# A change to a kernel

A Trainium2 kernel in raw Bass. Each change is traced through the code before it is run; then its result is given, and at the end why.

## The inputs

From the reference program:

~~~python
kernel_name = 'mk_gnn_preln_d1_gnn_r8_d8cb73'
_drawn_inputs = setup_inputs
def setup_inputs(seed: int=0):
    np.random.seed(seed)
    _w = jnp.asarray
    def _rec_inputs():
        import jax
        import jax.numpy as jnp
        _gk = jax.random.key(seed)
        x = -0.0001006 + 1 * jax.random.normal(jax.random.fold_in(_gk, 1), (12500, 48), jnp.float32)
        src = jax.random.randint(jax.random.fold_in(_gk, 2), (400000,), 0, 12500, jnp.int32)
        dst = jnp.minimum((12500 * jax.random.uniform(jax.random.fold_in(_gk, 3), (400000,)) ** 2.0).astype(jnp.int32), 99999)
        _o = jnp.argsort(dst, stable=True)
        src = src[_o]
        dst = dst[_o]
        edge_attr_32 = 0.000189758 + 1.00013 * jax.random.normal(jax.random.fold_in(_gk, 11), (400000, 32), jnp.float32)
        return (x, src, dst, edge_attr_32)
    x, src, dst, edge_attr_32 = _rec_inputs()
    def _L0_gnn_setup():
        import jax, jax.numpy as jnp
        import numpy as np
        N_NODES = 12500
        key = jax.random.key(seed)
        k1, k2, k3, k4, k5, k6 = jax.random.split(key, 6)
        node_dim, edge_dim, hidden = (48, 32, 128)
        E = 200000
        x = jax.random.normal(k1, (N_NODES, node_dim), dtype=jnp.float32)
        edge_index = jax.random.randint(k2, (2, E), 0, N_NODES, dtype=jnp.int64)
        edge_attr = jax.random.normal(k3, (E, edge_dim), dtype=jnp.float32)
        in_dim = 2 * node_dim + edge_dim
        s1 = 1.0 / np.sqrt(in_dim)
        s2 = 1.0 / np.sqrt(hidden)
        W1 = jax.random.uniform(k4, (in_dim, hidden), minval=-s1, maxval=s1, dtype=jnp.float32)
        b1 = jax.random.uniform(k5, (hidden,), minval=-s1, maxval=s1, dtype=jnp.float32)
        W2 = jax.random.uniform(k6, (hidden, node_dim), minval=-s2, maxval=s2, dtype=jnp.float32)
        b2 = jnp.zeros((node_dim,), dtype=jnp.float32)
        return {'x': x, 'edge_index': edge_index, 'edge_attr': edge_attr, 'W1': W1, 'b1': b1, 'W2': W2, 'b2': b2}
    _L0_gnn_all = _L0_gnn_setup()
    _L0_gnn_in = {k: v for k, v in _L0_gnn_all.items() if k in ('W1', 'b1', 'W2', 'b2')}
    del _L0_gnn_all
    return {'x': x, 'src': src, 'dst': dst, 'edge_attr_32': edge_attr_32, 'L0_gnn_W1': _L0_gnn_in['W1'], 'L0_gnn_b1': _L0_gnn_in['b1'], 'L0_gnn_W2': _L0_gnn_in['W2'], 'L0_gnn_b2': _L0_gnn_in['b2']}
def setup_inputs(seed=0):
    import zlib
    import numpy as np
    out = dict(_drawn_inputs(seed))
    spreads = {'L0_gnn_b2': (0.0, 0.1)}
    factors = {}
    for name, (base, spread) in spreads.items():
        noise = np.random.default_rng([zlib.crc32(name.encode()), seed]).standard_normal(out[name].shape)
        drawn = base * np.exp(spread * noise) if base else spread * noise
        out[name] = jnp.asarray(drawn.astype(out[name].dtype))
    for name, factor in factors.items():
        out[name] = (out[name] * factor).astype(out[name].dtype)
    return out
~~~

## The kernel

This version passes the check below. Parts that the changes do not touch are left out, as marked.

~~~python
from contextlib import ExitStack
import concourse.bass as bass
from concourse import mybir
F32 = mybir.dt.float32
I32 = mybir.dt.int32
F32R = mybir.dt.float32r
ALU = mybir.AluOpType
ACT = mybir.ActivationFunctionType
AX = mybir.AxisListType
ds = bass.ds
P = 128
BANK = 512
TILES = 4
SLOTS = 4
WIN = 48
EPS = 1e-5
PAD_NODE = 64
PERIOD = 8
# ... lines 19 to 26 left out
HT_SLOTS = 4
EARLY = 16
# ... lines 29 to 34 stand in the diff
ROUND_TILES = sum(STEP_TILES)
LEAD_TILES = LEAD // ROUND * ROUND_TILES
# ... lines 37 to 39 left out
EXTRA = 2
# ... lines 41 to 44 left out
def gnn(nc, x_rows, x_main, x_last, x_t, src_t, src_p, dst_t, dst_n, edge_t, w1, b1, w2, b2, out_t):
    feat, n_nodes = x_t.shape
    edge_feat, edge_cols = edge_t.shape
    hidden = w1.shape[1]
# ... lines 49 to 54 left out
    items = cycles - 1
    fetched = LEAD + cycles * PERIOD + EXTRA
# ... lines 57 to 68 left out
    e_row = 64
# ... lines 70 to 84 left out
    a_table = nc.dram_tensor("a_table", [padded, hidden], F32).ap()
    b_table = nc.dram_tensor("b_table", [padded, hidden], F32).ap()
# ... lines 87 to 90 left out
    with ctx:
        def sb(name, shape, dt=F32):
            return ctx.enter_context(nc.sbuf_tensor(name, shape, dt))
        def sem(name):
            return ctx.enter_context(nc.semaphore(name))
# ... lines 96 to 99 left out
        gath = sb("gath", [P, SLOTS, TILES, hidden])
        lhs = sb("lhs", [k_rows, SLOTS, e_cols])
# ... lines 102 to 110 stand in the diff
        h_tab = sb("h_tab", [P, BLOCKS * PARTS, words], F32R)
        early_c = sb("early_c", [P, EARLY_C, feat])
# ... lines 113 to 116 left out
        rhs_p = sb("rhs_p", [P, hidden])
# ... lines 118 to 123 left out
        stat = sb("stat", [P, 5, chunk_tiles])
        ident_r = sb("ident_r", [P, P], F32R)
# ... lines 126 to 133 stand in the diff
        iota_part = sb("iota_part", [P, 1])
        base_f = sb("base_f", [1, groups])
# ... lines 136 to 141 left out
        gen_idx = sb("gen_idx", [P, 2], I32)
        gen_dst = sb("gen_dst", [P, 2])
# ... lines 144 to 149 stand in the diff
        win_at = 2 * half_stage
        slot_cols = [STEP_TILES[u % ROUND] * P for u in range(SLOTS)]
        slot_at = [win_at + sum(slot_cols[0:u]) for u in range(SLOTS)]
        dst_bc = [nodes[e_row:e_row + WIN, slot_at[u]:slot_at[u] + slot_cols[u]] for u in range(SLOTS)]
        first_at = win_at + sum(slot_cols)
        first_node = nodes[e_row:e_row + WIN, first_at:first_at + groups]
# ... lines 156 to 159 left out
        gath_cols = gath[:].rearrange("p s t h -> p (s t h)")
        early_b = gath_cols[:, SLOTS * e_cols - EARLY_B * feat:SLOTS * e_cols].rearrange("p (t f) -> p t f", f=feat)
        assert EARLY_B * feat <= e_cols
        pack_low = (key_sb[:, 0:2, :].rearrange("p a c -> p (a c)")[:, 0:chunk_tiles * whole],
                    onehot[:].rearrange("p s t w -> p (s t w)")[:, 0:chunk_tiles * whole])
# ... lines 165 to 197 left out
        gen_z = gath[:, 0, 0, :]
        gen_b = gath[:, 1, 0, :]
        gen_a = gath[:, 2, 0, :]
        gen_zt = gath[:, 3, 0, :]
        ps = ctx.enter_context(nc.psum_tensor("ps", [P, 8, BANK], F32))
# ... lines 203 to 212 stand in the diff
        iota_ps = ps[:, 7, 0:WIN]
        key_iota_ps = ps[:, 7, WIN:WIN + BLOCKS]
# ... lines 215 to 218 left out
        w_in, we_in, w2_in = sem("w_in"), sem("we_in"), sem("w2_in")
        dst_in, dst_nat_in, src_in = sem("dst_in"), sem("dst_nat_in"), sem("src_in")
        dst_float, dst_row_stored = sem("dst_float"), sem("dst_row_stored")
# ... lines 222 to 228 stand in the diff
        stat_step, var_ready, std_ready, rstd_ready = sem("stat_step"), sem("var_ready"), sem("std_ready"), sem("rstd_ready")
# ... lines 230 to 238 left out
        summed, sums_copied, b2_ready = sem("summed"), sem("sums_copied"), sem("b2_ready")
        folded, out_added = sem("folded"), sem("out_added")
# ... lines 241 to 243 left out
        g_prod, g_msg, g_hot, g_sum, g_acc = sem("g_prod"), sem("g_msg"), sem("g_hot"), sem("g_sum"), sem("g_acc")
# ... lines 245 to 259 left out
        waited = sem("waited")
# ... lines 261 to 305 left out
        def p_group(c, it):
            return EARLY + LEAD + PERIOD + (c + it) * (PERIOD + 1)
        def place_p(c, it):
            return 2 * c + 1 + 2 * it if c < EARLY else c + EARLY + it
        def place_e(c, it):
            return 2 * c + 2 * it
        block = ctx.enter_context(nc.Block())
        @block.sync
        def _(sp):
# ... lines 315 to 329 left out
            for s in range(SLOTS):
                sp.dma_start(rhs[e_row:k_rows, s, :], w1[2 * feat:2 * feat + edge_feat, :]).then_inc(we_in, 16)
# ... lines 332 to 339 stand in the diff
                    sp.wait_ge(z_ready, s - SLOTS + 1)
                cols = step_tiles(k) * P
                sp.dma_start(dst_bc[u], dst_flat[:, ds(tile_of(k, it) * P, cols)].partition_broadcast(WIN)
                             ).then_inc(dst_loaded[u], 16)
                sp.dma_start(lhs[e_row:k_rows, u, 0:cols], edge_t[:, ds(tile_of(k, it) * P, cols)]).then_inc(loaded[u], 16)
            def load_key(c, it, first=False):
# ... lines 346 to 348 left out
                sp.dma_start(p_key, key_flat[:, ds(n * e_cols, e_cols)].partition_broadcast(P)).then_inc(p_key_in, 16)
            for c in range(chunks):
# ... lines 351 to 353 left out
                if c == 3:
                    sp.wait_ge(base_stored, 16)
                    sp.dma_start(base_bc, base_row.partition_broadcast(P)).then_inc(base_spread, 16)
# ... lines 357 to 365 left out
                if c == 5:
                    sp.dma_start(out_sb[:, win_at:bc_at], x_t[:, win_at:bc_at]).then_inc(xt_in, 16)
# ... lines 368 to 377 left out
            def load_a(k, it):
                g, u = group_of(k, it), k % SLOTS
                base = sp.value_load(base_i[0:1, ds(g, 1)], min_val=0, max_val=n_nodes - WIN)
                sp.dma_start(rhs[0:WIN, u, :], a_table[ds(base, WIN), :]).then_inc(loaded[u], 16)
            def store_front(k):
                part = slice(k * front_piece, (k + 1) * front_piece)
                if k == 0:
                    sp.wait_ge(settled_ready, 1)
                    sp.wait_ge(out_added, fetched - late)
                    sp.wait_ge(p_out_added, place_p(items - 1, 0))
                front_settled = sp.value_load(settled[0:1, 0:1], min_val=0, max_val=1)
                with sp.If(front_settled > 0):
                    sp.dma_start(out_t[:, part], out_sb[:, part]).then_inc(out_stored, 16)
                with sp.Else():
                    sp.nop()
            def load_tail(g, tile, place, first=False):
                if not first:
                    sp.wait_ge(p_z_ready, place)
                sp.dma_start(p_dst_bc, dst_flat[:, ds(tile * P, e_cols)].partition_broadcast(WIN)).then_inc(p_dst_in, 16)
                sp.dma_start(p_lhs[feat:e_row, :], edge_t[0:edge_feat // 2, ds(tile * P, e_cols)]).then_inc(p_loaded, 16)
# ... lines 398 to 400 left out
                sp.dma_start(rhs_p[e_row:e_row + WIN, :], a_table[ds(base, WIN), :]).then_inc(p_loaded, 16)
# ... lines 402 to 438 left out
            with sp.If(outside > 0):
                sp.wait_ge(out_added, fetched)
                sp.wait_ge(p_out_added, items + EARLY)
                def load_tile(t):
                    sp.dma_start(gen_idx[:, 0:1], src_t[:, ds(t, 1)], allow_slow_non_contiguous=True).then_inc(g_idx_in, 16)
                    sp.dma_start(gen_idx[:, 1:2], dst_t[:, ds(t, 1)], allow_slow_non_contiguous=True).then_inc(g_idx_in, 16)
                    sp.dma_start(lhs[e_row:k_rows, 1, 0:P], edge_t[:, ds(t * P, P)]).then_inc(g_e_in, 16)
                load_tile(0)
                with sp.Fori(1, true_tiles) as t:
                    sp.wait_ge(g_acc, t * rounds)
                    sp.sem_inc(waited)
                    load_tile(t)
                sp.wait_ge(g_acc, true_tiles * rounds)
            with sp.Else():
                sp.wait_ge(out_added, fetched)
                sp.wait_ge(p_out_added, items + EARLY)
            sp.dma_start(out_t[:, front:n_nodes], out_sb[:, front:n_nodes]).then_inc(out_stored, 16)
# ... lines 456 to 464 left out
        def _(pool):
# ... lines 466 to 468 left out
            nc.gpsimd.affine_select(out=ident[:], in_=ident[:], compare_op=ALU.not_equal, fill=1.0, base=0,
                                    pattern=[[-1, P]], channel_multiplier=1).then_inc(ident_ready, 1)
# ... lines 471 to 487 left out
            def gather_group(k, it):
                s, u = it * PERIOD + k, k % SLOTS
                pool.wait_ge(idx_ready, s + 1)
                pool.sem_inc(waited)
# ... lines 492 to 510 left out
            with pool.If(outside > 0):
                pool.wait_ge(summed, fetched)
                with pool.Fori(0, true_tiles) as t:
                    pool.wait_ge(g_idx_in, 32 * (t + 1))
                    pool.sem_inc(waited)
# ... lines 516 to 522 left out
        def _(act):
# ... lines 524 to 526 left out
            def keep_hi(c):
# ... lines 528 to 530 left out
                nc.scalar.copy(h_pair[:, c % 2, :, 0:feat], x_sb[:, c * chunk_tiles:(c + 1) * chunk_tiles, :]).then_inc(hi_ready, 1)
# ... lines 532 to 537 left out
            def take_ht(n):
# ... lines 539 to 541 left out
                nc.scalar.copy(h_t[0:2 * feat, n % HT_SLOTS, :], ps_ht[:, n % 2, :]).then_inc(ht_ready, 1)
# ... lines 543 to 550 left out
            act.wait_ge(ident_ready, 1)
            nc.scalar.copy(ident_r[:], ident[:]).then_inc(ident_copied, 1)
            root(0)
            act.wait_ge(w_in, 80)
            nc.scalar.copy(w_ab[:, 0, :, :], w_raw[:]).then_inc(w_hi_ready, 1)
            keep_hi(0)
            take_ht(0)
            for c in range(chunks):
                for u in range(units):
# ... lines 560 to 568 left out
                    if c == chunks - 1 and u == 0:
                        act.wait_ge(src_in, 32)
                        for s in range(SLOTS):
                            nc.scalar.copy(idx[:, s, 0:step_tiles(s)], src_sb[:, ds(tile_of(s, 0), step_tiles(s))]
                                           ).then_inc(idx_ready, 1)
            act.wait_ge(iota_ready, 4)
            nc.scalar.copy(iota_ps, iota_gen[:, 0:WIN]).then_inc(iota_copied, 1)
            nc.scalar.copy(key_iota_ps, key_iota[:]).then_inc(iota_copied, 1)
            act.wait_ge(w2_in, 32)
# ... lines 578 to 582 left out
            act.wait_ge(rel_ready, kinds)
            act.wait_ge(first_ready, 1)
            def take_idx(k, it):
                s, u, n = it * PERIOD + k, k % SLOTS, step_tiles(k)
                act.wait_ge(summed, s - SLOTS + 1)
                nc.scalar.copy(idx[:, u, 0:n], src_sb[:, ds(tile_of(k, it), n)]).then_inc(idx_ready, 1)
# ... lines 589 to 610 stand in the diff
                act.wait_ge(p_run_done, n * runs + r + 1)
                act.wait_ge(p_mask_ready, n + 1)
                if q == 0 and (t >= 2 or c):
                    act.wait_ge(p_h_ready, n * TILES + t - 1)
                act.sem_inc(waited)
                for j in range(RUN_PARTS[q]):
                    at_j = RUN_PARTS[0] * q + j
                    m = nc.scalar.activation(p_sel[:, t % 2, :, at_j], ps_run[:, q, j * words:(j + 1) * words], ACT.Copy,
                                             scale=p_mask[:, at_j, t:t + 1])
                m.then_inc(p_picked, 1)
            def keep_tail_h(place):
                act.wait_ge(p_dst_hot_t, place + 1)
                act.wait_ge(p_turned, place + 1)
                nc.scalar.copy(p_lhs[0:feat, :], ps_p[0:feat, :]).then_inc(p_lhs_ready, 1)
            def keep_early(c, it):
                if c:
                    act.wait_ge(p_turned, place_e(c - 1, it) + 1)
                else:
                    act.wait_ge(early_ready, 3)
                nc.scalar.copy(early_now[:], early_h[:, ds(it * TILES + c * TILES, TILES), :]).then_inc(early_kept, 1)
            def rectify_tail(place, first=False):
                if not first:
                    act.wait_ge(p_folded, place)
                act.sem_inc(waited)
                nc.scalar.activation(p_b2_deg[e_row:e_row + WIN, :], b2_bc[e_row:e_row + WIN, :], ACT.Copy,
                                     scale=p_deg[e_row:e_row + WIN, :]).then_inc(p_b2_ready, 1)
                act.wait_ge(p_z_ready, place + 1)
                nc.scalar.activation(p_r, ps_p.rearrange("p (t h) -> p t h", t=TILES), ACT.Relu).then_inc(p_r_ready, 1)
            def cycle(c, it, first=False, final=False):
                for j in range(PERIOD + EXTRA if final else PERIOD):
# ... lines 641 to 645 left out
                        rectify(k - 3, it)
                    if j == 0 and not first:
# ... lines 648 to 659 stand in the diff
                        rectify_tail(place_e(c - 1, it), c == 1)
                    if j == 4 and not first:
                        keep_tail_h(place_p(c - 1, it))
# ... lines 663 to 670 left out
                    if j == 6 and not first:
                        rectify_tail(place_p(c - 1, it))
# ... lines 673 to 681 left out
            act.dma_start(out_sb[:, bc_at:n_nodes], x_t[:, bc_at:n_nodes]).then_inc(xt_in, 16)
# ... lines 683 to 690 left out
            cycle(cycles - 1, 0, final=True)
# ... lines 692 to 701 stand in the diff
                with act.Fori(0, true_tiles) as t:
# ... lines 703 to 705 left out
                    nc.scalar.copy(gen_zt, ps[:, 1, 0:P]).then_inc(g_rt, 1)
# ... lines 707 to 709 left out
        def _(dve):
            def stats(c, between=None, aside=None):
                xc = x_sb[:, c * chunk_tiles:(c + 1) * chunk_tiles, :]
                nc.vector.tensor_reduce(stat[:, 0, :], xc, AX.X, ALU.add).then_inc(stat_step, 1)
# ... lines 714 to 716 left out
                nc.vector.scalar_tensor_tensor(
                    xc, stat[:, 0, :].unsqueeze(2).to_broadcast([P, chunk_tiles, feat]), -1.0 / feat, xc,
                    ALU.mult, ALU.add).then_inc(stat_step, 1)
# ... lines 720 to 723 left out
                nc.vector.tensor_reduce(stat[:, 1, :], sq, AX.X, ALU.add).then_inc(stat_step, 1)
# ... lines 725 to 767 left out
            def early_stats(q):
# ... lines 769 to 772 left out
                nc.vector.tensor_reduce(early_stat[:, 0, part], xc, AX.X, ALU.add).then_inc(early_step, 1)
                dve.wait_ge(early_step, 4 * q + 1)
                nc.vector.scalar_tensor_tensor(
                    xc, early_stat[:, 0, part].unsqueeze(2).to_broadcast([P, count, feat]), -1.0 / feat, xc,
                    ALU.mult, ALU.add).then_inc(early_step, 1)
# ... lines 778 to 780 left out
                nc.vector.tensor_reduce(early_stat[:, 1, part], sq, AX.X, ALU.add).then_inc(early_step, 1)
                dve.wait_ge(early_step, 4 * q + 4)
                nc.vector.tensor_scalar(early_stat[:, 2, part], early_stat[:, 1, part], 1.0 / feat, EPS, ALU.mult, ALU.add
# ... lines 784 to 786 left out
            nc.vector.memset(lhs[0:e_row, :, :], 0.0).then_inc(ones_ready, 1)
# ... lines 788 to 792 left out
                                    ).then_inc(w_lo_ready, 1)
# ... lines 794 to 806 stand in the diff
            dve.wait_ge(x_rest, 16)
            dve.wait_ge(x_tail, 16)
            def find_bases():
                dve.wait_ge(dst_in, 16)
                for tiles, bases in zip(by_kind(dst_sb[0:1, :]), bases_by_kind(base_f[:])):
                    nc.vector.tensor_scalar(bases, tiles[..., 0], float(n_nodes - WIN), None, ALU.min).then_inc(base_step, 1)
# ... lines 813 to 817 left out
            def split_keys():
                dve.wait_ge(src_in, 32)
                src_f, part_f, key_f = key_sb[:, 0, :].bitcast(I32), key_sb[:, 1, :], key_sb[:, 2, :]
                nc.vector.tensor_scalar(part_f, src_f, 1.0 / span, 0.25 / span - 0.5, ALU.mult, ALU.add).then_inc(key_step, 1)
                dve.wait_ge(key_step, 1)
                nc.vector.tensor_scalar(part_f, part_f, float(3 << 22), None, ALU.add).then_inc(key_step, 1)
# ... lines 824 to 826 left out
                nc.vector.scalar_tensor_tensor(key_f, part_f, -float(span), src_f, ALU.mult, ALU.add).then_inc(key_step, 1)
            def find_rel():
# ... lines 829 to 833 left out
                for rel, tiles, bases in zip(by_kind(dst_rel[:]), by_kind(dst_sb[:]), bases_by_kind(base_bc)):
                    nc.vector.tensor_tensor(rel, tiles, bases.unsqueeze(len(tiles.shape) - 1).to_broadcast(tiles.shape),
                                            ALU.subtract).then_inc(rel_ready, 1)
# ... lines 837 to 843 left out
            def sum_inside():
                dve.wait_ge(inside_step, 2 * COUNT_PIECES)
                nc.vector.tensor_reduce(covered[:], counted[:], AX.X, ALU.add).then_inc(inside_step, 1)
# ... lines 847 to 871 left out
            def write_early():
# ... lines 873 to 875 left out
                dve.wait_ge(rel_ready, kinds)
# ... lines 877 to 891 left out
            def make_hot(k, it):
                s, u, n = it * PERIOD + k, k % SLOTS, step_tiles(k)
                if k >= SLOTS:
                    dve.wait_ge(summed, s - SLOTS + 1)
# ... lines 896 to 899 left out
            def make_hot_t(k, it):
# ... lines 901 to 903 left out
                if k >= SLOTS:
                    dve.wait_ge(z_ready, s - SLOTS + 1)
                    dve.wait_ge(b2_ready, s - SLOTS + 1)
                cols = step_tiles(k) * P
                nc.vector.tensor_scalar(lhs[0:WIN, u, 0:cols], dst_bc[u], first_node[:, ds(g, 1)], None,
                                        ALU.is_equal, ALU.add, accum_out=deg[:, u:u + 1]).then_inc(hott_ready, 1)
            def add_z(k, it):
# ... lines 911 to 914 left out
                z = gath[:, u, 0:n, :].rearrange("p t h -> p (t h)")
                nc.vector.tensor_tensor(z, ps_z[:, k % 2, 0:n * P], z, ALU.add).then_inc(z_added, 1)
# ... lines 917 to 923 stand in the diff
                    dve.wait_ge(p_out_added, after_p + 1)
# ... lines 925 to 931 stand in the diff
                if t == 0:
# ... lines 933 to 940 left out
            def part_masks(c, it):
# ... lines 942 to 944 left out
                nc.vector.tensor_tensor(
                    p_above, src_sb[:, ds(p_tile(c, it), TILES)].unsqueeze(1).to_broadcast([P, PARTS + 1, TILES]),
# ... lines 947 to 959 left out
            def unpack_words(c, it):
# ... lines 961 to 964 left out
                if c:
                    dve.wait_ge(p_turned, place_p(c - 1, it) + 1)
# ... lines 967 to 982 left out
            def dst_hot_tail(tile, place, first=False):
                if not first:
                    dve.wait_ge(p_summed, place)
# ... lines 986 to 989 left out
            def dst_hot_t_tail(g, place, first=False):
                dve.wait_ge(p_dst_in, 16 * (place + 1))
                dve.wait_ge(p_loaded, 48 * (place + 1))
                if not first:
                    dve.wait_ge(p_z_ready, place)
                    dve.wait_ge(p_b2_ready, place)
# ... lines 996 to 998 left out
            def add_out_tail(g, place, it, k):
                base = dve.value_load(base_i[0:1, ds(g, 1)], min_val=0, max_val=n_nodes - WIN)
                dve.wait_ge(p_folded, place + 1)
                dve.wait_ge(out_added, it * PERIOD + k + 1)
                nc.vector.tensor_tensor(out_sb[:, ds(base, WIN)], ps_out_p, out_sb[:, ds(base, WIN)], ALU.add
                                        ).then_inc(p_out_added, 1)
            def cycle(c, it, first=False, final=False, more=True):
                for j in range(PERIOD + EXTRA if final else PERIOD):
# ... lines 1007 to 1016 left out
                    if j == 3 and not first:
                        dst_hot_t_tail(p_group(c - 1, it), place_p(c - 1, it))
# ... lines 1019 to 1022 left out
                    if j == 0 and 0 < c <= EARLY:
                        dst_hot_tail((c - 1 + it) * TILES, place_e(c - 1, it), c == 1)
                    if j == 4 and not first:
                        dst_hot_tail(p_tile(c - 1, it), place_p(c - 1, it))
# ... lines 1027 to 1030 left out
                    if j == 7 and more:
                        key_hot(0, c + 1, it)
# ... lines 1033 to 1039 stand in the diff
                        if ends_e and j == 5:
# ... lines 1041 to 1053 stand in the diff
                        part_masks(c, it)
                    if first and j == 4:
# ... lines 1056 to 1075 left out
            dve.wait_ge(rel_ready, kinds)
# ... lines 1077 to 1093 left out
            cycle(cycles - 2, 0, more=False)
            cycle(cycles - 1, 0, final=True, more=False)
# ... lines 1096 to 1104 stand in the diff
                dve.wait_ge(iota_ready, 6)
                with dve.Fori(0, true_tiles) as t:
                    dve.wait_ge(g_idx_in, 32 * (t + 1))
                    nc.vector.tensor_scalar(gen_dst[:, 0:1], dst_rel[:, ds(t, 1)], 0.0, None, ALU.is_ge).then_inc(g_step, 1)
                    dve.wait_ge(g_step, 6 * t + 1)
                    nc.vector.scalar_tensor_tensor(gen_dst[:, 1:2], dst_rel[:, ds(t, 1)], float(WIN), gen_dst[:, 0:1],
                                                   ALU.is_lt, ALU.mult).then_inc(g_step, 1)
                    dve.wait_ge(g_step, 6 * t + 2)
                    nc.vector.tensor_scalar(gen_dst[:, 0:1], gen_dst[:, 1:2], -1.0, 1.0, ALU.mult, ALU.add
                                            ).then_inc(g_step, 1)
                    dve.wait_ge(g_step, 6 * t + 3)
                    nc.vector.scalar_tensor_tensor(gen_dst[:, 1:2], gen_idx[:, 1:2], 1.0, gen_dst[:, 0:1],
                                                   ALU.add, ALU.mult).then_inc(g_step, 1)
                    dve.wait_ge(g_step, 6 * t + 4)
                    nc.vector.scalar_tensor_tensor(gen_rel[:], gen_dst[:, 1:2].to_broadcast([P, gen_k]), -1.0,
                                                   gen_off[:], ALU.add, ALU.subtract)
                    dve.wait_ge(g_gathered, 32 * (t + 1))
                    dve.wait_ge(g_z, t + 1)
                    nc.vector.tensor_tensor(gen_z, ps[:, 0, 0:hidden], gen_b, ALU.add).then_inc(g_step, 1)
# ... lines 1124 to 1130 stand in the diff
                        k = t * rounds + r
                        nc.vector.tensor_tensor(gen_oh[:], iota_gen[:].unsqueeze(1).to_broadcast([P, gen_k, gen_cols]),
# ... lines 1133 to 1137 left out
                        part = out_sb[:, ds(r * (gen_k * gen_cols), gen_k * gen_cols)].rearrange(
                            "p (k n) -> p k n", k=gen_k)
                        nc.vector.tensor_tensor(part, ps[0:feat, 3:3 + gen_k, 0:gen_cols], part, ALU.add).then_inc(g_acc, 1)
# ... lines 1141 to 1144 left out
        def _(pe):
            def turn_h(n):
# ... lines 1147 to 1150 left out
                for j in range(2):
                    mm = nc.tensor.matmul(ps_ht[:, n % 2, j * P:(j + 1) * P],
                                          h_pair[:, n // units % 2, 2 * (n % units) + j, :], ident_r[:],
                                          start=True, stop=True)
                mm.then_inc(h_turned, 1)
            def products(n):
# ... lines 1157 to 1159 left out
                for j in range(2):
                    for w in range(2):
                        mm = nc.tensor.matmul(ps_ab[:, n % 4, j, :],
                                              h_t[:, n % HT_SLOTS, j * P:(j + 1) * P],
                                              w_ab[:, w, :, :].rearrange("p t h -> p (t h)"), start=(w == 0), stop=(w == 1))
                mm.then_inc(prod_ready, 1)
# ... lines 1166 to 1176 left out
            pe.wait_ge(w2_in, 32)
            pe.wait_ge(ab_ready, chunks * units)
            def make_z(k, it):
# ... lines 1180 to 1183 left out
                for t in range(step_tiles(k)):
                    mm = nc.tensor.matmul(ps_z[:, k % 2, t * P:(t + 1) * P], lhs[:, u, t * P:(t + 1) * P],
                                          rhs[:, u, :], start=True, stop=True)
                mm.then_inc(z_ready, 1)
            def make_sums(k, it):
                s, u = it * PERIOD + k, k % SLOTS
                pe.wait_ge(r_ready, s + 1)
                for t in range(step_tiles(k)):
# ... lines 1192 to 1202 stand in the diff
                    pe.wait_ge(p_picked, n * runs + r - 1)
                for i in range(BLOCKS):
                    first, m = i + RUN_PARTS[0] * BLOCKS * q, RUN_PARTS[q]
                    mm = nc.tensor.matmul(
# ... lines 1207 to 1209 left out
                mm.then_inc(p_run_done, 1)
            def turn_p(c, it):
                pe.wait_ge(p_unpacked, 2 * (c + it + 1))
                pe.sem_inc(waited)
                for t in range(TILES):
                    mm = nc.tensor.transpose(ps_p[0:feat, t * P:(t + 1) * P], p_h[:, t, :], ident[:])
                mm.then_inc(p_turned, 1)
            def turn_e(c, it):
                pe.wait_ge(early_kept, c + it + 1)
                pe.sem_inc(waited)
                for t in range(TILES):
                    mm = nc.tensor.transpose(ps_p[0:feat, t * P:(t + 1) * P], early_now[:, t, :], ident[:])
                mm.then_inc(p_turned, 1)
            def make_z_tail(place):
                pe.wait_ge(p_lhs_ready, place + 1)
                for t in range(TILES):
                    mm = nc.tensor.matmul(ps_p[:, t * P:(t + 1) * P], p_lhs[:, t * P:(t + 1) * P], rhs_p[:],
                                          start=True, stop=True)
                mm.then_inc(p_z_ready, 1)
            def make_sums_tail(place):
                pe.wait_ge(p_r_ready, place + 1)
                pe.wait_ge(p_dst_hot, place + 1)
                for t in range(TILES):
                    mm = nc.tensor.matmul(ps_sum_p, p_r[:, t, :], p_onehot[:, t, :], start=(t == 0), stop=(t == TILES - 1))
                mm.then_inc(p_summed, 1)
# ... lines 1235 to 1241 stand in the diff
                pe.wait_ge(inside_step, 2 * COUNT_PIECES + 1)
                pe.wait_ge(p_picked, items * runs)
                nc.tensor.matmul(ps_cov, covered[:], ones_col[:], start=True, stop=True).then_inc(cov_summed, 1)
            def cycle(c, it, first=False, final=False):
                ends_e = 0 < c <= EARLY
                for j in range(PERIOD + EXTRA if final else PERIOD):
# ... lines 1248 to 1250 left out
                    if j == 3 and ends_e:
                        make_sums_tail(place_e(c - 1, it))
                    if j == 3 and not first:
                        turn_p(c - 1, it)
                    if j == 1 and ends_e:
                        make_z_tail(place_e(c - 1, it))
                    if j == 5 and not first:
                        make_z_tail(place_p(c - 1, it))
                    if j == 7 and not first:
                        make_sums_tail(place_p(c - 1, it))
                    if j == 7 and c < EARLY:
# ... lines 1262 to 1268 stand in the diff
                    if j == 0 and c > 1:
# ... lines 1270 to 1276 stand in the diff
            make_z(2, 0)
# ... lines 1278 to 1289 left out
            for k in range(fetched, fetched + 3):
# ... lines 1291 to 1298 stand in the diff
            outside = pe.value_load(flag[0:1, 0:1], min_val=0, max_val=n_edges)
            with pe.If(outside > 0):
                pe.wait_ge(out_added, fetched)
                pe.wait_ge(p_out_added, items + EARLY)
                with pe.Fori(0, true_tiles) as t:
                    pe.wait_ge(g_e_in, 16 * (t + 1))
                    pe.sem_inc(waited)
                    nc.tensor.matmul(ps[:, 0, 0:hidden], lhs[e_row:k_rows, 1, 0:P], rhs[e_row:k_rows, 0, :],
                                     start=True, stop=True).then_inc(g_z, 1)
# ... lines 1308 to 1314 stand in the diff
                        pe.wait_ge(g_hot, t * rounds + r + 1)
                        for k in range(gen_k):
                            mm = nc.tensor.matmul(ps[0:feat, 3 + k, 0:gen_cols], gen_msg[:], gen_oh[:, k, :].bitcast(F32),
                                                  start=True, stop=True)
                        mm.then_inc(g_sum, 1)
            with pe.Else():
                pe.nop()
_INS = ["x_rows", "x_main", "x_last", "x_t", "src_t", "src_p", "dst_t", "dst_n", "edge_t", "w1", "b1", "w2", "b2"]
def layouts(x, src, dst, edge, w1, b1, w2, b2):
# ... lines 1324 to 1351 left out
~~~

## The check

Each version is built for the chip and then run in the instruction-level simulator with its race detector on. The run must end, and the outputs must be finite and agree with the reference within bounds. A version can fail by a data race, a semaphore race, a deadlock, NaN or inf, wrong values, a read of memory that it has not written, or a refusal by the build. The simulator fills memory that was never written with NaN and refuses most reads of bytes that still belong to an earlier tile.

## Change 1, to the kernel above

~~~diff
--- before.py
+++ after.py
@@ -29,6 +29,7 @@
 EARLY_A = 32
 EARLY_B = 8
 EARLY_C = 24
+FOLD = 4
 LEAD = 4
 STEP_TILES = (3, 3)
 ROUND = len(STEP_TILES)
@@ -102,9 +103,8 @@
         rhs = sb("rhs", [k_rows, SLOTS, hidden])
         onehot = sb("onehot", [P, SLOTS, TILES, WIN])
         deg = sb("deg", [WIN, SLOTS])
-        b2_deg = sb("b2_deg", [e_row + WIN, 2, feat])
-        pair_ident = sb("pair_ident", [e_row + WIN, 2 * WIN])
-        sums = sb("sums", [P, 2 * WIN])
+        deg_diag = sb("deg_diag", [P, 2, FOLD * WIN])
+        sums = sb("sums", [P, FOLD * WIN])
         sums_p = sb("sums_p", [P, WIN])
         idx = sb("idx", [P, SLOTS, TILES], I32)
         work = sb("work", [P, node_tiles * feat])
@@ -126,8 +126,8 @@
         h_t = sb("h_t", [h_rows, HT_SLOTS, 2 * P], F32R)
         w_raw = sb("w_raw", [h_rows, 2, hidden])
         w_ab = sb("w_ab", [h_rows, 2, 2, hidden], F32R)
-        w2_sb = sb("w2_sb", [hidden, feat])
-        b2_bc = sb("b2_bc", [P, feat])
+        w2_wide = sb("w2_wide", [hidden, P])
+        b2_wide = sb("b2_wide", [P, P])
         ident = sb("ident", [P, P])
         ones_col = sb("ones_col", [P, 1])
         iota_gen = sb("iota_gen", [P, gen_cols])
@@ -144,6 +144,7 @@
         gen_rel = sb("gen_rel", [P, gen_k])
         gen_off = sb("gen_off", [P, gen_k])
         gen_msg = sb("gen_msg", [P, feat])
+        w2_sb, b2_bc = w2_wide[:, 0:feat], b2_wide[:, 0:feat]
         out_sb = nodes[0:feat, 0:n_nodes]
         half_stage = chunk_tiles * 2 * hidden
         ab_stage = nodes[:, 0:2 * half_stage].rearrange("p (b j t h) -> p b j t h", b=2, j=chunk_tiles, t=2)
@@ -203,10 +204,10 @@
         ps_ab = ps[:, 0:4, :].rearrange("p s (j w) -> p s j w", j=2)
         ps_ht = ps[0:2 * feat, 4:6, 0:2 * P]
         ps_z = ps[:, 0:2, :]
-        ps_sum = ps[:, 2, 0:2 * WIN]
-        ps_out = ps[0:feat, 3, 0:2 * WIN]
-        ps_sum_p = ps[:, 2, 2 * WIN:3 * WIN]
-        ps_out_p = ps[0:feat, 3, 2 * WIN:3 * WIN]
+        ps_sum = ps[:, 2, 0:FOLD * WIN]
+        ps_out = ps[:, 3, 0:FOLD * WIN]
+        ps_sum_p = ps[:, 2, FOLD * WIN:(FOLD + 1) * WIN]
+        ps_out_p = ps[0:feat, 3, FOLD * WIN:(FOLD + 1) * WIN]
         ps_cov = ps[0:1, 4, 0:1]
         ps_run = ps[:, 4:6, 0:RUN_PARTS[0] * words]
         ps_p = ps[:, 6, :]
@@ -222,7 +223,7 @@
         tail_zero, ident_zero, ident_ready = sem("tail_zero"), sem("ident_zero"), sem("ident_ready")
         ones_ready, iota_ready, iota_copied = sem("ones_ready"), sem("iota_ready"), sem("iota_copied")
         base_step, base_ready, base_stored, base_spread = sem("base_step"), sem("base_ready"), sem("base_stored"), sem("base_spread")
-        rel_ready, pair_zero, pair_ready = sem("rel_ready"), sem("pair_zero"), sem("pair_ready")
+        rel_ready, wide_ready = sem("rel_ready"), sem("wide_ready")
         first_ready, inside_step = sem("first_ready"), sem("inside_step")
         cov_summed, flag_ready = sem("cov_summed"), sem("flag_ready")
         settled_step, settled_ready = sem("settled_step"), sem("settled_ready")
@@ -332,8 +333,8 @@
             sp.dma_start(rhs_p[0:feat, :], w1[feat:2 * feat, :]).then_inc(we_in, 16)
             sp.dma_start(rhs_p[feat:e_row, :], w1[2 * feat:2 * feat + edge_feat // 2, :]).then_inc(we_in, 16)
             sp.dma_start(rhs_p[e_row + WIN:P, :], w1[2 * feat + edge_feat // 2:2 * feat + edge_feat, :]).then_inc(we_in, 16)
-            sp.dma_start(w2_sb[:], w2).then_inc(w2_in, 16)
-            sp.dma_start(b2_bc[:], b2.partition_broadcast(P)).then_inc(w2_in, 16)
+            sp.dma_start(w2_sb, w2).then_inc(w2_in, 16)
+            sp.dma_start(b2_bc, b2.partition_broadcast(P)).then_inc(w2_in, 16)
             def load_edges(k, it, first):
                 s, u = it * PERIOD + k, k % SLOTS
                 if not first:
@@ -589,22 +590,24 @@
             def weigh_b2(k, it):
                 s, u = it * PERIOD + k, k % SLOTS
                 act.wait_ge(hott_ready, s + 1)
-                if k >= 4:
-                    act.wait_ge(folded, it * (PERIOD // 2) + k // 2 - 1)
+                if k >= 2 * FOLD:
+                    act.wait_ge(folded, it * (PERIOD // FOLD) + k // FOLD - 1)
                 act.sem_inc(waited)
-                r = e_row * (k % 2)
-                nc.scalar.activation(b2_deg[r:r + WIN, k // 2 % 2, :], b2_bc[0:WIN, :], ACT.Copy, scale=deg[:, u:u + 1]
-                                     ).then_inc(b2_ready, 1)
+                c0 = k % FOLD * WIN
+                nc.scalar.activation(deg_diag[0:WIN, k // FOLD % 2, c0:c0 + WIN], ident[0:WIN, 0:WIN], ACT.Copy,
+                                     scale=deg[:, u:u + 1]).then_inc(b2_ready, 1)
             def rectify(k, it):
                 s, u = it * PERIOD + k, k % SLOTS
                 act.wait_ge(z_added, s + 1)
                 z = gath[:, u, 0:step_tiles(k), :]
                 nc.scalar.activation(z, z, ACT.Relu).then_inc(r_ready, 1)
-            def copy_sums(k, it):
+            def copy_sums(k, it, n=FOLD):
                 act.wait_ge(summed, it * PERIOD + k + 1)
-                nc.scalar.copy(sums[:], ps_sum).then_inc(sums_copied, 1)
-            def copy_sums_tail(place):
+                nc.scalar.copy(sums[:, 0:n * WIN], ps_sum[:, 0:n * WIN]).then_inc(sums_copied, 1)
+            def copy_sums_tail(place, k, it):
                 act.wait_ge(p_summed, place + 1)
+                act.wait_ge(summed, it * PERIOD + k + 1)
+                act.sem_inc(waited)
                 nc.scalar.copy(sums_p[:], ps_sum_p).then_inc(p_copied, 1)
             def pick(r, c, it):
                 n, t, q = c + it, r // 2, r % 2
@@ -648,12 +651,12 @@
                         pick(runs - 1, c - 1, it)
                     if j > 0 and not final:
                         pick(j - 1, c, it)
-                    if j % 2 == 0:
+                    if (k - 3) % FOLD == FOLD - 1:
                         copy_sums(k - 3, it)
                     if j == 0 and c > 1:
-                        copy_sums_tail(place_p(c - 2, it))
+                        copy_sums_tail(place_p(c - 2, it), k - 3, it)
                     if j == 4 and 0 < c <= EARLY:
-                        copy_sums_tail(place_e(c - 1, it))
+                        copy_sums_tail(place_e(c - 1, it), k - 3, it)
                     if j == 0 and 0 < c <= EARLY:
                         keep_tail_h(place_e(c - 1, it))
                     if j == 2 and 0 < c <= EARLY:
@@ -692,10 +695,10 @@
             for k in range(fetched, fetched + 3):
                 weigh_b2(k - 3, 0)
                 rectify(k - 3, 0)
-                if k % 2 == 0:
-                    copy_sums(k - 3, 0)
+                if (k - 3) % FOLD == FOLD - 1 or k - 3 == fetched - 1:
+                    copy_sums(k - 3, 0, (k - 3) % FOLD + 1)
                 if k == fetched:
-                    copy_sums_tail(place_p(items - 1, 0))
+                    copy_sums_tail(place_p(items - 1, 0), k - 3, 0)
             act.wait_ge(flag_ready, 1)
             outside = act.value_load(flag[0:1, 0:1], min_val=0, max_val=n_edges)
             with act.If(outside > 0):
@@ -794,13 +797,9 @@
             dve.wait_ge(x_second, 16)
             def set_pair():
                 nc.vector.memset(rhs[0:e_row, :, :], 0.0).then_inc(ones_ready, 1)
-                nc.vector.memset(b2_deg[:], 0.0).then_inc(pair_zero, 1)
-                nc.vector.memset(pair_ident[:], 0.0).then_inc(pair_zero, 1)
-                dve.wait_ge(ident_ready, 1)
-                dve.wait_ge(pair_zero, 2)
-                nc.vector.tensor_copy(pair_ident[0:WIN, 0:WIN], ident[0:WIN, 0:WIN]).then_inc(pair_ready, 1)
-                nc.vector.tensor_copy(pair_ident[e_row:e_row + WIN, WIN:2 * WIN],
-                                      ident[e_row:e_row + WIN, e_row:e_row + WIN]).then_inc(pair_ready, 1)
+                nc.vector.memset(deg_diag[:], 0.0).then_inc(wide_ready, 1)
+                nc.vector.memset(w2_wide[:, feat:P], 0.0).then_inc(wide_ready, 1)
+                nc.vector.memset(b2_wide[:, feat:P], 0.0).then_inc(wide_ready, 1)
                 nc.vector.memset(h_tab[:, node_tiles:BLOCKS * PARTS, :].bitcast(F32), 0.0).then_inc(wide_zero, 1)
             stats(1, 0, set_pair)
             write_h(1)
@@ -917,7 +916,7 @@
             def add_out(k, it, after_p=None, beside_p=None):
                 bases = [dve.value_load(base_i[0:1, ds(group_of(k - 1 + h, it), 1)], min_val=0, max_val=n_nodes - WIN)
                          for h in range(2)]
-                dve.wait_ge(folded, it * (PERIOD // 2) + k // 2 + 1)
+                dve.wait_ge(folded, it * (PERIOD // FOLD) + k // FOLD + 1)
                 if beside_p is not None:
                     dve.wait_ge(p_folded, beside_p + 1)
                 if after_p is not None:
@@ -925,7 +924,8 @@
                 for h in range(2):
                     if k > 1 or h:
                         dve.wait_ge(out_added, it * PERIOD + k - 1 + h)
-                    nc.vector.tensor_tensor(out_sb[:, ds(bases[h], WIN)], ps_out[:, h * WIN:(h + 1) * WIN],
+                    c0 = (k - 1 + h) % FOLD * WIN
+                    nc.vector.tensor_tensor(out_sb[:, ds(bases[h], WIN)], ps_out[0:feat, c0:c0 + WIN],
                                             out_sb[:, ds(bases[h], WIN)], ALU.add).then_inc(out_added, 1)
             def key_hot(t, c, it):
                 n = c + it
@@ -1033,7 +1033,7 @@
                     make_hot(k, it)
                     make_hot_t(k, it)
                     ends_e = 0 < c <= EARLY
-                    if j % 2:
+                    if j % 2 and k > 6:
                         beside, after = None, None
                         if c > 1:
                             beside, after = {1: (place_p(c - 2, it), None), 3: (None, place_p(c - 2, it))}.get(j, (None, None))
@@ -1041,13 +1041,13 @@
                             beside = place_e(c - 1, it)
                         if ends_e and j == 7:
                             after = place_e(c - 1, it)
-                        if k == 5:
+                        if k == 7:
                             dve.wait_ge(xt_in, 64)
-                        add_out(k - 4, it, after, beside)
+                        add_out(k - 6, it, after, beside)
                     if j == 1 and c > 1:
-                        add_out_tail(p_group(c - 2, it), place_p(c - 2, it), it, k - 4)
+                        add_out_tail(p_group(c - 2, it), place_p(c - 2, it), it, k - 6)
                     if j == 5 and ends_e:
-                        add_out_tail(c - 1 + it, place_e(c - 1, it), it, k - 4)
+                        add_out_tail(c - 1 + it, place_e(c - 1, it), it, k - 6)
                     if j == 7 and c < EARLY:
                         dst_hot_t_tail(c + it, place_e(c, it), first)
                     if j == 0 and not final:
@@ -1096,9 +1096,10 @@
             for k in range(fetched, fetched + 3):
                 add_z(k - 3, 0)
                 if k % 2:
-                    add_out(k - 4, 0, None, place_p(items - 1, 0))
-                    add_out_tail(p_group(items - 1, 0), place_p(items - 1, 0), 0, k - 4)
-            add_out(fetched - 1, 0, place_p(items - 1, 0))
+                    add_out(k - 6, 0, None, place_p(items - 1, 0))
+                    add_out_tail(p_group(items - 1, 0), place_p(items - 1, 0), 0, k - 6)
+            add_out(fetched - 3, 0, place_p(items - 1, 0))
+            add_out(fetched - 1, 0)
             dve.wait_ge(flag_ready, 1)
             outside = dve.value_load(flag[0:1, 0:1], min_val=0, max_val=n_edges)
             with dve.If(outside > 0):
@@ -1124,7 +1125,7 @@
                     dve.wait_ge(g_step, 6 * t + 5)
                     nc.vector.tensor_tensor(gen_z, gen_z, gen_a, ALU.add).then_inc(g_step, 1)
                     dve.wait_ge(g_prod, t + 1)
-                    nc.vector.tensor_tensor(gen_msg[:], ps[:, 2, 0:feat], b2_bc[:], ALU.add).then_inc(g_msg, 1)
+                    nc.vector.tensor_tensor(gen_msg[:], ps[:, 2, 0:feat], b2_bc, ALU.add).then_inc(g_msg, 1)
                     dve.wait_ge(g_step, 6 * t + 6)
                     dve.sem_inc(waited)
                     with dve.Fori(0, rounds) as r:
@@ -1192,11 +1193,11 @@
                     mm = nc.tensor.matmul(ps_sum[:, k % 2 * WIN:(k % 2 + 1) * WIN], gath[:, u, t, :], onehot[:, u, t, :],
                                           start=(t == 0), stop=(t == step_tiles(k) - 1))
                 mm.then_inc(summed, 1)
-            def fold(k, it):
-                pe.wait_ge(sums_copied, it * (PERIOD // 2) + k // 2 + 1)
-                nc.tensor.matmul(ps_out, w2_sb[:], sums[:], start=True, stop=False)
-                nc.tensor.matmul(ps_out, b2_deg[:, k // 2 % 2, :], pair_ident[:], start=False, stop=True
-                                 ).then_inc(folded, 1)
+            def fold(k, it, n=FOLD):
+                pe.wait_ge(sums_copied, it * (PERIOD // FOLD) + k // FOLD + 1)
+                nc.tensor.matmul(ps_out[:, 0:n * WIN], w2_wide[:], sums[:, 0:n * WIN], start=True, stop=False)
+                nc.tensor.matmul(ps_out[:, 0:n * WIN], b2_wide[:], deg_diag[:, k // FOLD % 2, 0:n * WIN],
+                                 start=False, stop=True).then_inc(folded, 1)
             def run_p(r, c, it):
                 n, t, q = c + it, r // 2, r % 2
                 if r >= 2 or c:
@@ -1235,7 +1236,7 @@
             def fold_tail(place):
                 pe.wait_ge(p_copied, place + 1)
                 pe.wait_ge(p_b2_ready, place + 1)
-                nc.tensor.matmul(ps_out_p, w2_sb[:], sums_p[:], start=True, stop=False)
+                nc.tensor.matmul(ps_out_p, w2_sb, sums_p[:], start=True, stop=False)
                 nc.tensor.matmul(ps_out_p, p_b2_deg[e_row:e_row + WIN, :], ident[e_row:e_row + WIN, e_row:e_row + WIN],
                                  start=False, stop=True).then_inc(p_folded, 1)
             def count_all():
@@ -1262,7 +1263,7 @@
                         turn_e(c, it)
                     if not final:
                         run_p(j, c, it)
-                    if j % 2 == 0:
+                    if (k - 3) % FOLD == FOLD - 1:
                         fold(k - 3, it)
                     if final and j == 2:
                         count_all()
@@ -1270,7 +1271,7 @@
                         fold_tail(place_p(c - 2, it))
                     if j == 4 and ends_e:
                         fold_tail(place_e(c - 1, it))
-            pe.wait_ge(pair_ready, 2)
+            pe.wait_ge(wide_ready, 3)
             make_z(0, 0)
             make_z(1, 0)
             make_sums(0, 0)
@@ -1291,8 +1292,8 @@
                 if k == fetched:
                     make_z(k - 1, 0)
                 make_sums(k - 3, 0)
-                if k % 2 == 0:
-                    fold(k - 3, 0)
+                if (k - 3) % FOLD == FOLD - 1 or k - 3 == fetched - 1:
+                    fold(k - 3, 0, (k - 3) % FOLD + 1)
                 if k == fetched:
                     fold_tail(place_p(items - 1, 0))
             pe.wait_ge(flag_ready, 1)
@@ -1308,7 +1309,7 @@
                     pe.wait_ge(g_r, t + 1)
                     nc.tensor.transpose(ps[:, 1, 0:P], gen_z, ident[:]).then_inc(g_turned, 1)
                     pe.wait_ge(g_rt, t + 1)
-                    nc.tensor.matmul(ps[:, 2, 0:feat], gen_zt, w2_sb[:], start=True, stop=True).then_inc(g_prod, 1)
+                    nc.tensor.matmul(ps[:, 2, 0:feat], gen_zt, w2_sb, start=True, stop=True).then_inc(g_prod, 1)
                     pe.wait_ge(g_msg, t + 1)
                     pe.sem_inc(waited)
                     with pe.Fori(0, rounds) as r:
~~~

### Trace

1. The diff, hunk by hunk:
- `FOLD = 4` is added.
- SBUF: `b2_deg` and `pair_ident` go, `deg_diag` [P,2,192] comes, and `sums` grows from 96 to 192 columns.
- `w2_wide` and `b2_wide` are [.,128]. `w2_sb` and `b2_bc` become their first `feat` columns.
- PSUM: `ps_sum` is bank 2 columns 0:192 and `ps_out` is bank 3 columns 0:192 on all partitions. The tail regions move to 192:240.
- Semaphores: `wide_ready` replaces `pair_zero` and `pair_ready`.
- ACT: `weigh_b2`, `copy_sums` and `copy_sums_tail` (a new `summed` wait), and their call sites.
- DVE: `set_pair`, `add_out` columns and counts, calls delayed from k-4 to k-6, and the epilogue.
- PE: `fold`, `fold_tail`, their call sites, and the epilogue. The `make_sums` matmul stands as context only.

2. Space. Per partition, `deg_diag` is 1536 bytes, `sums` gains 384, and each wide array gains 320. 768 bytes leave with `b2_deg` and `pair_ident`. Net growth is 1792 bytes; the total cannot be formed from the printed lines.

3. New operands. `w2_wide` columns 48:128 and `b2_wide` columns 48:128 are memset by DVE, and columns 0:48 are loaded by DMA under `w2_in`. PE waits `w2_in` 32 and `wide_ready` 3. The second fold matmul contracts 128 partitions of `b2_wide` with `deg_diag`. Rows 48:128 of `deg_diag` stay zero and rows 0:48 carry degree times identity, so each column yields b2 times its degree. Output M=128 and N=192 fit one bank. The algebra holds.

4. Is the `deg_diag` memset ordered with ACT's first write? `weigh_b2` waits `hott_ready`, which DVE raises in `make_hot_t`, issued after the memset on its strict FIFO. Reuse: k=8 writes slot 0 and waits `folded` >= 8//4-1 = 1, which is the fold of steps 0 to 3. k=12 writes slot 1 and waits 2. Those are the right values.

5. Fold schedule. With LEAD 4, k = 4+8c+j, so k-3 ≡ 1+j mod 8, and folds fall at j=2 (residue 3) and j=6 (residue 7). `PERIOD // FOLD` = 2 counts per period match. For k-3=3, `sums_copied` >= 3//4+1 = 1; for 7 it is 2. ACT uses the same condition, so every fold has its copy.

6. Which columns do steps 0, 1, 2, 3 fill before the first copy? `copy_sums(3)` waits `summed` 4 and reads `ps_sum[:, 0:192]`. The writer is `nc.tensor.matmul(ps_sum[:, k % 2 * WIN:(k % 2 + 1) * WIN], ...)`, which the hunk leaves unchanged:
- k=0 writes 0:48.
- k=1 writes 48:96.
- k=2 writes 0:48 again with start=True, overwriting step 0's sum.
- k=3 writes 48:96 and overwrites step 1's.
Columns 96:192 receive nothing from `make_sums`.

7. What do bank 2 columns 96:192 hold? `ps_ab` is `ps[:, 0:4, :]`, and `products` fills both 256-column halves of bank `n % 4`, so bank 2 was written in full by n=2. The bytes are old finite table products, not NaN or never-written memory. The old tail region at 96:144 has moved to 192:240, so nothing refreshes them.

8. Consumer. `add_out` takes `c0 = (k - 1 + h) % FOLD * WIN`. Step 0 adds columns 0:48, which carry step 2's sums, at step 0's base. Step 1 gets step 3's. Steps 2 and 3 add W2 times stale products at their windows. A middle group, 8 to 11, repeats this: 8 gets 10's, 9 gets 11's, and 10 and 11 get stale values. Half of the message sums from the main path are lost and unrelated values are added, a large error in `out_sb`.

9. Does any left-out line repair this? The column slice of the single writer is printed and uses `k % 2`; the reader and `add_out` are printed too.

10. Steady-state order on bank 2. PE issues `fold(3)`, which waits `sums_copied`, before `make_sums(4)`, so the copy ends before the next write. `copy_sums_tail` at j=0 and j=4 now waits `summed` of k-3, and `fold_tail` waits `p_copied` before PE goes on to the next `make_sums`. Bank 2 is closed there.

11. Steady-state order on bank 3. `add_out` runs at j=3 (residue 1), 5 (3), 7 (5) and 1 (7). The fold at j=6 needs `summed` of its step, hence `r_ready`, hence `add_z` of j=6, after the j=5 read in DVE order. The fold at j=2 is likewise behind the j=1 read. `fold_tail` at j=0 needs `p_copied`, now behind `add_z` of j=0 and so behind the j=7 read. The j=1 read waits `p_folded` through `beside`.

12. First and last trips. `add_out(1)` runs at k=7 and needs `folded` 1, from PE at k=6: no cycle. In the epilogue fetched ≡ 6 mod 8, so folds come at fetched-3 (n=4) and fetched-1 (n=2). DVE's order is `add_out(fetched - 5)`, tail, `add_z(fetched-1)`, `add_out(fetched-3)`, `add_out(fetched-1)`.

13. Can the last fold meet `add_out(fetched-3)`? That read takes columns 96:192 of bank 3 while the fold writes 0:96. The fold is behind `add_z(fetched-1)`, but that read is issued after this `add_z`, and no printed PE wait covers it. The bytes are disjoint yet the bank is shared; the Trainium skill's PSUM page says a TensorE write and a VectorE read collide on one bank and quadrant even at disjoint columns. Here the fold must still await rectify, three matmuls and a copy, while DVE has two short adds left, so an actual overlap is improbable. This is a possible second fault, dependent on whether the conflict is judged by ordering or by overlap.

14. Weighing. The overwritten and stale sums occur on every schedule, from the first group of four on, and stay finite. The bank 3 overlap at the very end is only possible. No wait cycle and no illegal operand was found. The forecast is finite outputs far from the reference, with a bank conflict at the epilogue as the main alternative.

Verdict before the run: it gives wrong values (chance of passing: 2 in 100).

### Result

The version failed with a data race.

~~~text
PsumBankConflict: PSUM bank conflict (core 0): PE WRITE(ps) and the earlier DVE READ(ps) both use PSUM bank 3, partitions 0-31, and nothing orders them: the earlier instruction is DVE instruction #5700 and engine PE is only synchronized with DVE instructions through #5698.
Prior Instruction I-7333 : DVE TensorTensor out=[dt.float32@nodes_set:R[DVE_tmp_7336][[12544, 48], [1, 48]]] in=[dt.float32@ps_set+1680:[[4096, 48], [1, 48]], dt.float32@nodes_set:R[DVE_tmp_7336][[12544, 48], [1, 48]]] op=AluOpType.add  update:S[out_added]++1
Current Instruction I-9307 :  PE Matmult wait:S[sums_copied]>=220 out=[dt.float32@ps_set+1536:[[4096, 128], [1, 96]]] in=[dt.float32@sums_set:[[192, 128], [1, 96]], dt.float32@w2_wide_set:[[128, 128], [1, 128]]] start_tensor_calc=True stop_tensor_calc=False tile_size=(128, 128) tile_position=(0, 0) 
~~~

## Trying a fix

Step 13: DVE #5700, offset 1680, is column 144, `add_out(fetched - 3)` with h=1. PE, synchronized through #5698, writes columns 0:96 after `sums_copied` 220. That fold must await `out_added` `fetched - 2`. Step 6's `k % 2` slip needs `k % FOLD` as well.

~~~diff
--- before.py
+++ after.py
@@ -1191,5 +1191,5 @@
                 pe.wait_ge(r_ready, s + 1)
                 for t in range(step_tiles(k)):
-                    mm = nc.tensor.matmul(ps_sum[:, k % 2 * WIN:(k % 2 + 1) * WIN], gath[:, u, t, :], onehot[:, u, t, :],
+                    mm = nc.tensor.matmul(ps_sum[:, k % FOLD * WIN:(k % FOLD + 1) * WIN], gath[:, u, t, :], onehot[:, u, t, :],
                                           start=(t == 0), stop=(t == step_tiles(k) - 1))
                 mm.then_inc(summed, 1)
@@ -1294,4 +1294,6 @@
                 make_sums(k - 3, 0)
                 if (k - 3) % FOLD == FOLD - 1 or k - 3 == fetched - 1:
+                    if k - 3 == fetched - 1:
+                        pe.wait_ge(out_added, fetched - 2)
                     fold(k - 3, 0, (k - 3) % FOLD + 1)
                 if k == fetched:
~~~

The count `fetched - 2` is reached exactly when both reads of `add_out(fetched - 3)` are done, and those need only the earlier fold and the tail fold, so no cycle forms. Later increments are ordered after the counted ones. The four column blocks now match the copy, fold and adds. The remaining risk is a hidden count or value error in left-out lines. It looks small, since the first run reached the last fold without another conflict. Chance of passing: 90 in 100.

The patched version passed the check.

The pass confirms the order for the last fold and finite, agreeing values with the two edits together; neither was tested alone, and the patched version was not run on a chip. The wait cures the fault. The forecast's "need only the earlier fold and the tail fold" omits `add_z(fetched - 1, 0)`, queued ahead; PE issues `make_z(fetched - 1, 0)` before the last fold, so there is still no cycle. By the printed order, issuing that `add_out` before this `add_z` would also order the pair; this was not run.

## Why change 1 failed

The rule comes from the message and from the Trainium skill's PSUM page: a TensorE write and a VectorE read must be kept apart per bank and quadrant, even at disjoint columns. The page reports errors and corrupted reads when they overlap. A chip is exposed, though the fold's longer chain makes overlap unlikely; not run.

Before the change, `add_out(k - 4, ...)` at `fetched + 1` handled step `fetched - 3` ahead of `add_z(fetched - 1, 0)`, so the last fold's own chain covered that read.

The trace in hindsight. Step 14 went wrong. Step 13 had found the exact pair and that "no printed PE wait covers it", but added that "an actual overlap is improbable", and step 14 then called it "only possible". Step 13 had left open whether the checker judges by ordering or by overlap; step 14 weighed it as if by overlap. The check is stated to run with a race detector, which pointed to ordering, and the message confirms it with "nothing orders them". Under that rule the missing order counts on every schedule. It is also met during the run, while wrong values are compared only at its end.

Steps 6 to 8 describe a real fault by the code. It was masked here, since the run stopped at the conflict; its numerical result alone was not run. The patched version does not have it, since it writes at `k % FOLD`. The counts in steps 2, 4, 5 and 12 hold on recount.

To carry over. When a change batches steps and delays the PSUM reads, check the partial last batch separately: its writer may come before the previous batch's reads in the same bank. Rank an unordered pair of accesses by two engines to one bank and quadrant as a certain failure under an ordering-based race check, ahead of wrong values.
